# A change to a kernel

A Trainium2 kernel in Tile for eight cores. Each change is traced through the code before it is run; then its result is given, and at the end why.

## The inputs

From the reference program:

~~~python
kernel_name = 'mk_xattn_ffn_d1_seqx_r4_e438a9'
~~~

The reference program's inputs, by name, type and shape, before any split over the cores:

~~~text
x: bfloat16 [8, 512, 256]
ctx_1024: bfloat16 [8, 512, 256]
L0_xattn_Wq: bfloat16 [256, 256]
L0_xattn_bq: bfloat16 [256]
L0_xattn_Wk: bfloat16 [256, 256]
L0_xattn_bk: bfloat16 [256]
L0_xattn_Wv: bfloat16 [256, 256]
L0_xattn_bv: bfloat16 [256]
L0_xattn_gamma: bfloat16 [256]
L0_xattn_beta: bfloat16 [256]
L0_ffn_gate_w: bfloat16 [8, 256]
L0_ffn_expert_w: bfloat16 [8, 256, 256]
~~~

## The kernel

This version passes the check below.

~~~python
from concourse import bass, mybir
BF = mybir.dt.bfloat16
F32 = mybir.dt.float32
I32 = mybir.dt.int32
U32 = mybir.dt.uint32
ALU = mybir.AluOpType
AF = mybir.ActivationFunctionType
ET = mybir.EngineType
def input_shard_spec():
    sp = (("core_a", "core_b", "hbm"), None, None)
    return {"x": sp, "ctx_1024": sp}
def kernel(tc, ins, outs):
    nc = tc.nc
    with (
        tc.sbuf_pool(name="const", bufs=1) as cp,
        tc.sbuf_pool(name="work", bufs=2) as wp,
        tc.sbuf_pool(name="ptile", bufs=8) as pp,
        tc.psum_pool(name="psum", bufs=1) as sp,
        tc.manual_schedule(),
    ):
        _body(tc, nc, ins, outs[0], cp, wp, pp, sp)
def _body(tc, nc, ins, out, cp, wp, pp, sp):
    x, ctx = ins["x"], ins["ctx_1024"]
    x_sb = cp.tile([128, 4, 256], BF, name="x_sb")
    ctxT = cp.tile([128, 2, 512], BF, name="ctxT")
    wk = cp.tile([128, 2, 256], BF, name="wk")
    wq = cp.tile([128, 2, 256], BF, name="wq")
    wvT = cp.tile([128, 2, 256], BF, name="wvT")
    weT = cp.tile([128, 2, 2048], BF, name="weT")
    rows = cp.tile([1, 2, 16, 2, 16], BF, name="rows")
    bvb = cp.tile([128, 256], BF, name="bvb")
    wkD = cp.tile([128, 2, 16, 2, 16], BF, name="wkD")
    wqD = cp.tile([128, 2, 16, 2, 16], BF, name="wqD")
    gb = cp.tile([128, 2, 256], BF, name="gb")
    gw = cp.tile([8, 256], BF, name="gw")
    xr = x[0].rearrange("(c p) f -> p c f", p=128)
    nc.sync.dma_start(out=x_sb[:, 0, :], in_=xr[:, 0, :])
    nc.scalar.dma_start(out=wk[:], in_=ins["L0_xattn_Wk"][:, :].rearrange("(b p) i -> p b i", p=128))
    nc.sync.dma_start_transpose(out=ctxT[:], in_=ctx[0])
    nc.scalar.dma_start(out=wq[:], in_=ins["L0_xattn_Wq"][:, :].rearrange("(b p) i -> p b i", p=128))
    nc.scalar.dma_start(out=x_sb[:, 1, :], in_=xr[:, 1, :])
    nc.sync.dma_start_transpose(out=wvT[:], in_=ins["L0_xattn_Wv"][:, :])
    nc.sync.dma_start_transpose(out=weT[:], in_=ins["L0_ffn_expert_w"][:, :, :].rearrange("e f h -> (e f) h"))
    one1 = cp.tile([128, 128], BF, name="one1")
    onesm = cp.tile([128, 512], BF, name="onesm")
    ident = cp.tile([128, 128], BF, name="ident")
    negI = cp.tile([128, 128], BF, name="negI")
    iota8 = cp.tile([128, 8], F32, name="iota8")
    iotai = cp.tile([128, 8], I32, name="iotai")
    V = cp.tile([128, 4, 16, 32], BF, name="V")
    xb = cp.tile([128, 4, 256], BF, name="xb")
    st1 = cp.tile([128, 4, 6], F32, name="st1")
    mv1 = cp.tile([128, 4, 2], F32, name="mv1")
    rs1 = cp.tile([128, 4], F32, name="rs1")
    xn = cp.tile([128, 4, 256], BF, name="xn")
    KT = cp.tile([128, 4, 512], BF, name="KT")
    QT = cp.tile([128, 4, 512], BF, name="QT")
    xnT = cp.tile([128, 2, 512], BF, name="xnT")
    biasc = cp.tile([128, 8], F32, name="biasc")
    gT = cp.tile([128, 2, 8], BF, name="gT")
    warm = cp.tile([1, 1], F32, name="warm")
    mhalf = cp.tile([128, 4], F32, name="mhalf")
    chk = cp.tile([128, 4], F32, name="chk")
    okc = cp.tile([128, 4], F32, name="okc")
    o3 = cp.tile([128, 258], BF, name="o3")
    ev3 = cp.tile([128, 8, 258], BF, name="ev3")
    okm = cp.tile([128, 1], BF, name="okm")
    flag = cp.tile([1, 1], I32, name="flag")
    nc.vector.memset(one1[:], 1.0)
    nc.vector.memset(onesm[:], 1.0)
    nc.vector.memset(mhalf[:], -0.5)
    nc.scalar.activation(out=warm[:], in_=one1[0:1, 0:1], func=AF.Exp)
    nc.gpsimd.dma_start(out=rows[:, 0], in_=ins["L0_xattn_bk"][:].rearrange("(h d) -> h d", d=16).unsqueeze(1).to_broadcast([16, 2, 16]).unsqueeze(0))
    nc.gpsimd.dma_start(out=rows[:, 1], in_=ins["L0_xattn_bq"][:].rearrange("(h d) -> h d", d=16).unsqueeze(1).to_broadcast([16, 2, 16]).unsqueeze(0))
    nc.gpsimd.affine_select(out=ident[:], in_=one1[:], compare_op=ALU.is_equal, fill=0.0, base=0, pattern=[[-1, 128]], channel_multiplier=1)
    nc.gpsimd.dma_start(out=x_sb[:, 2:4, :], in_=xr[:, 2:4, :])
    nc.gpsimd.dma_start(out=bvb[:], in_=ins["L0_xattn_bv"][:].unsqueeze(0).to_broadcast([128, 256]))
    nc.vector.memset(V[:].rearrange("p a b c -> p (a b c)").bitcast(U32), 0)
    def rstd(dst, var):
        nc.vector.tensor_scalar_add(dst, var, 1e-5)
        nc.gpsimd.tensor_tensor(out=dst, in0=dst, in1=mhalf[:, 0 : dst.shape[1]], op=ALU.pow)
    def ln1a(cs):
        for c in cs:
            nc.vector.bn_stats(st1[:, c, :], x_sb[:, c, :])
        for c in cs:
            nc.vector.bn_aggr(mv1[:, c, :], st1[:, c, :])
        lo, hi = cs[0], cs[-1] + 1
        rstd(rs1[:, lo:hi], mv1[:, lo:hi, 1])
    def ln1b(c):
        nc.vector.tensor_scalar(out=xn[:, c, :], in0=x_sb[:, c, :], scalar1=mv1[:, c, 0:1], scalar2=rs1[:, c : c + 1], op0=ALU.subtract, op1=ALU.mult)
    def wdup(ps, dst, src, h0, h1, eng):
        n = (h1 - h0) * 32
        b0 = h0 // 8
        for kb in range(2):
            nc.tensor.matmul(
                ps[:, kb * n : (kb + 1) * n],
                lhsT=src[:, b0, kb * 128 : (kb + 1) * 128],
                rhs=ident[:, 16 * (h0 - 8 * b0) : 16 * (h1 - 8 * b0)].rearrange("p (h d) -> p h d", d=16).unsqueeze(2).to_broadcast([128, h1 - h0, 2, 16]),
                start=True, stop=True, skip_group_check=True,
            )
        if eng is None:
            return
        sv = ps[:, 0 : 2 * n].rearrange("p (k m) -> p k m", k=2)
        dv = dst[:, :, h0:h1].rearrange("p k h j d -> p k (h j d)")
        if eng == "act":
            nc.scalar.activation(out=dv, in_=sv, func=AF.Copy)
        else:
            nc.vector.tensor_copy(dv, sv)
    def bank(i, shape=(128, 512), dt=F32):
        return sp.tile(list(shape), dt, name="b%d" % i, offset=2048 * i)
    def wdev(ps, dst, c):
        nc.vector.tensor_copy(dst[:, :, 4 * c : 4 * c + 4].rearrange("p k h j d -> p k (h j d)"), ps[:, 0:256].rearrange("p (k m) -> p k m", k=2))
    def dup(ap, c):
        return ap[:, 4 * c : 4 * c + 4].rearrange("p h j d -> p (h j d)")
    def dummy(k, n=512, ps=None):
        ps = ps or bank(6)
        for _ in range(k):
            nc.tensor.matmul(ps[:, 0:n], lhsT=onesm[:, 0:128], rhs=onesm[:, 0:n], start=True, stop=True, skip_group_check=True)
    def biases(bps):
        for i in range(2):
            for c in range(4):
                j = 4 * i + c
                nc.tensor.matmul(bps[:, j : j + 1], lhsT=dup(rows[:, i], c), rhs=onesm[0:1, 0:1], start=True, stop=True, skip_group_check=True)
        nc.vector.tensor_copy(biasc[:], bps[:, 0:8])
    def xtr(b, cs):
        n = len(cs) * 128
        ps = bank(b, [128, 2, 256], BF)
        for i, c in enumerate(cs):
            for kb in range(2):
                nc.tensor.transpose(ps[:, kb, i * 128 : (i + 1) * 128], xn[:, c, kb * 128 : (kb + 1) * 128], ident[:])
        nc.vector.tensor_copy(xnT[:, :, cs[0] * 128 : (cs[-1] + 1) * 128], ps[:, :, 0:n])
    pairs = [(0, (0, 1, 2, 3), qq) for qq in range(4)]
    pairs += [(c, (2 * kp, 2 * kp + 1), qh) for c in range(1, 4) for qh in range(2) for kp in range(2)]
    NP = len(pairs)
    def qk(t, S, hls):
        c, kcs, qq = t
        w = 512 // len(kcs)
        for kk, kc in enumerate(kcs):
            for hl in hls:
                o = (hl % 2) * 512 + kk * w
                dst = S[hl // 2][:, o : o + w]
                src = QT[32 * hl : 32 * hl + 32, c, :]
                if c:
                    dst = dst.rearrange("p (q r) -> p q r", r=32)
                    src = src.rearrange("p (r q) -> p q r", q=16)[:, 8 * qq : 8 * qq + 8, :]
                else:
                    src = src[:, qq * 128 : (qq + 1) * 128]
                nc.tensor.matmul(dst, lhsT=KT[32 * hl : 32 * hl + 32, c, kc * 128 : (kc + 1) * 128], rhs=src, start=True, stop=True, skip_group_check=True, tile_position=(32 * hl, 0))
    ring = [0]
    def stile(j=None):
        if j is None:
            j = ring[0] = (ring[0] + 1) % 3
        return sp.tile([128, 1024], F32, name="S%d" % j, offset=4096 * j)
    def ex(S):
        P = pp.tile([128, 1024], BF, name="P")
        nc.scalar.activation(out=P[:], in_=S[:], func=AF.Exp, scale=0.5, bias=-24.0)
        return P
    def pv(acc, P, t):
        c, kcs, qq = t
        w = 512 // len(kcs)
        for kk, kc in enumerate(kcs):
            for hl in range(4):
                o = (hl % 2) * 512 + kk * w
                nc.tensor.matmul(acc[32 * hl : 32 * hl + 32, qq * w : (qq + 1) * w], lhsT=V[:, kc, 4 * c + hl, :], rhs=P[hl // 2][:, o : o + w], start=kc == 0, stop=kc == 3, tile_position=(0, 32 * hl), skip_group_check=True)
    def state(c):
        d = dict(
            zt=wp.tile([128, 16, 32], F32, name="zt"),
            rec=wp.tile([128, 16], F32, name="rec"),
            y=wp.tile([128, 256], BF, name="y"),
            s1=wp.tile([128, 12], F32, name="s1"),
            m1=wp.tile([128, 2], F32, name="m1"),
            r1=wp.tile([128, 1], F32, name="r1"),
            t=wp.tile([128, 256], F32, name="t"),
            x2=wp.tile([128, 256], BF, name="x2"),
            s2=wp.tile([128, 6], F32, name="s2"),
            m2=wp.tile([128, 2], F32, name="m2"),
            r2=wp.tile([128, 1], F32, name="r2"),
            sc=wp.tile([128, 8], F32, name="sc"),
            mx=wp.tile([128, 8], F32, name="mx"),
            ix=wp.tile([128, 8], U32, name="ix"),
            oh=wp.tile([128, 8], F32 if c >= 2 else BF, name="ohl" if c >= 2 else "oh"),
            xT=wp.tile([128, 2, 128], BF, name="xT"),
            o=wp.tile([128, 256], BF, name="o"),
            sm=wp.tile([128, 1], BF, name="sm"),
            nt=wp.tile([128, 256], BF, name="nt"),
            h=wp.tile([128, 256], BF, name="h"),
            xs=wp.tile([128, 256], F32, name="xs"),
            gj=wp.tile([128, 16], F32, name="gj"),
        )
        return d
    def z1(c, d, acc, h):
        zt, rec = d["zt"], d["rec"]
        q = slice(8 * h, 8 * h + 8)
        if c == 0:
            if h == 0:
                nc.vector.transpose(zt[:], acc[:].rearrange("p (r q) -> p q r", q=16))
        else:
            nc.vector.transpose(zt[:, q, :], acc[:, 256 * h : 256 * h + 256].rearrange("p (q r) -> p q r", r=32))
        nc.vector.reciprocal(rec[:, q], zt[:, q, 16])
    def z2(c, d, h, eng):
        zt, rec, y = d["zt"], d["rec"], d["y"]
        q = slice(8 * h, 8 * h + 8)
        f = slice(128 * h, 128 * h + 128)
        eng.tensor_tensor(out=zt[:, q, 0:16], in0=zt[:, q, 0:16], in1=rec[:, q].unsqueeze(2).to_broadcast([128, 8, 16]), op=ALU.mult)
        eng.tensor_tensor(out=y[:, f].rearrange("p (q d) -> p q d", d=16), in0=zt[:, q, 0:16], in1=xn[:, c, f].rearrange("p (q d) -> p q d", d=16), op=ALU.add)
    def z3(d, h):
        nc.vector.bn_stats(d["s1"][:, 6 * h : 6 * h + 6], d["y"][:, 128 * h : 128 * h + 128])
    def stat1(d):
        nc.vector.bn_aggr(d["m1"][:], d["s1"][:])
        rstd(d["r1"][:], d["m1"][:, 1:2])
    def guard(c, d):
        nc.vector.scalar_tensor_tensor(out=d["gj"][:], in0=d["zt"][:, :, 16], scalar=d["m1"][:, 1:2], in1=d["rec"][:], op0=ALU.add, op1=ALU.add, accum_out=chk[:, c : c + 1])
    def guard_row():
        nc.vector.tensor_scalar(out=okc[:], in0=chk[:], scalar1=1e30, scalar2=None, op0=ALU.is_le)
        with nc.allow_low_precision(reason="0 or 1"):
            nc.vector.tensor_reduce(out=o3[:, 256:258], in_=okc[:].unsqueeze(1).to_broadcast([128, 2, 4]), axis=mybir.AxisListType.X, op=ALU.min)
    def x2_pool(c, d):
        nc.vector.tensor_scalar(out=d["nt"][:], in0=d["y"][:], scalar1=d["m1"][:, 0:1], scalar2=d["r1"][:], op0=ALU.subtract, op1=ALU.mult)
        nc.gpsimd.tensor_tensor(out=d["t"][:], in0=d["nt"][:], in1=gb[:, 0, :], op=ALU.mult)
        nc.gpsimd.tensor_tensor(out=d["x2"][:], in0=d["t"][:], in1=xb[:, c, :], op=ALU.add)
    def x2_t(d):
        nc.vector.scalar_tensor_tensor(out=d["t"][:], in0=d["y"][:], scalar=d["m1"][:, 0:1], in1=gb[:, 0, :], op0=ALU.subtract, op1=ALU.mult)
    def x2_dve(c, d, acc_sum):
        with nc.allow_low_precision(reason="row sum feeds a bf16 matmul operand"):
            nc.vector.scalar_tensor_tensor(out=d["x2"][:], in0=d["t"][:], scalar=d["r1"][:], in1=xb[:, c, :], op0=ALU.mult, op1=ALU.add, accum_out=d["sm"][:] if acc_sum else None)
    def stat2(d):
        nc.vector.bn_stats(d["s2"][:], d["x2"][:])
        nc.vector.bn_aggr(d["m2"][:], d["s2"][:])
        rstd(d["r2"][:], d["m2"][:, 1:2])
    def hnorm(d):
        nc.vector.tensor_scalar(out=d["h"][:], in0=d["x2"][:], scalar1=d["m2"][:, 0:1], scalar2=d["r2"][:], op0=ALU.subtract, op1=ALU.mult)
        nc.gpsimd.tensor_tensor(out=d["xs"][:], in0=d["x2"][:], in1=d["h"][:], op=ALU.add)
    def htr(d):
        tp = bank(7, [128, 2, 128], BF)
        for kb in range(2):
            nc.tensor.transpose(tp[:, kb, :], d["h"][:, kb * 128 : (kb + 1) * 128], ident[:])
        nc.vector.tensor_copy(d["xT"][:], tp[:])
    def gate(d, gps):
        for kb in range(2):
            nc.tensor.matmul(gps, lhsT=d["xT"][:, kb, :], rhs=gT[:, kb, :], start=kb == 0, stop=kb == 1, skip_group_check=True)
        nc.vector.tensor_copy(d["sc"][:], gps)
        nc.vector.max(d["mx"][:], d["sc"][:])
        nc.vector.max_index(d["ix"][:], d["mx"][:], d["sc"][:])
        nc.vector.tensor_scalar(out=d["oh"][:], in0=iota8[:], scalar1=d["ix"][:, 0:1], scalar2=None, op0=ALU.is_equal)
    def ohb_mm(d, n):
        m = bank(7)
        for i in range(4):
            e = 4 * n + i
            nc.tensor.matmul(m[:, i * 128 : (i + 1) * 128], lhsT=d["oh"][:, e : e + 1].to_broadcast([128, 128]), rhs=ident[:], start=True, stop=True, skip_group_check=True)
        d["ohb"] = m
        if n == 0:
            d["xm"] = wp.tile([128, 2, 8, 128], BF, name="xm")
    def ohb_tt(d, n):
        for kb in range(2):
            nc.vector.tensor_tensor(
                out=d["xm"][:, kb, 4 * n : 4 * n + 4, :],
                in0=d["ohb"][:].rearrange("p (e q) -> p e q", e=4),
                in1=d["xT"][:, kb, :].unsqueeze(1).to_broadcast([128, 4, 128]),
                op=ALU.mult,
            )
    def experts_m(d, es):
        if 0 in es:
            d["sel"] = bank(7)[:, 0:256]
        for e in es:
            for kb in range(2):
                nc.tensor.matmul(d["sel"], lhsT=d["xm"][:, kb, e, :], rhs=weT[:, kb, e * 256 : (e + 1) * 256], start=e == 0 and kb == 0, stop=e == 7 and kb == 1, skip_group_check=True)
    def out_h(d):
        nc.vector.tensor_tensor(out=d["o"][:], in0=d["sel"], in1=d["xs"][:], op=ALU.add)
    def exp_mm(d, n, e_):
        for kb in range(2):
            nc.tensor.matmul(e_, lhsT=d["xT"][:, kb, :], rhs=weT[:, kb, n * 512 : (n + 1) * 512], start=kb == 0, stop=kb == 1, skip_group_check=True)
    def exp_sel(d, n, e_, eng):
        tmp = d["tmp%d" % n] = wp.tile([128, 2, 256], BF, name="tmp%d" % n)
        if eng == "act":
            for i in range(2):
                e = 2 * n + i
                nc.scalar.activation(out=tmp[:, i, :], in_=e_[:, i * 256 : (i + 1) * 256], func=AF.Copy, scale=d["oh"][:, e : e + 1])
        else:
            nc.vector.tensor_tensor(out=tmp[:], in0=e_.rearrange("p (e f) -> p e f", e=2), in1=d["oh"][:, 2 * n : 2 * n + 2].unsqueeze(2).to_broadcast([128, 2, 256]), op=ALU.mult)
    def exp_acc(d, n, sel, start, stop):
        for i in range(2):
            nc.tensor.matmul(sel, lhsT=ident[:], rhs=d["tmp%d" % n][:, i, :], start=start and i == 0, stop=stop and i == 1, skip_group_check=True)
    def send(c, d):
        every = wp.tile([128, 8, 256], BF, name="every")
        with tc.collective(replica_groups=[list(range(8))], shared_outs=[every[:]], sems=1) as cc:
            (recv,) = cc.sems
            cc.remote_dma_broadcast_einops(every[:], d["o"][:], remote_sem=recv, repeat="R p f -> S p R f")
            cc.wait_inc(recv, 16, acquire=[every[:]])
        nc.sync.dma_start(out=out[:, c * 128 : (c + 1) * 128, :].rearrange("r p f -> p r f"), in_=every[:])
    def wd(ps, dst, src, c, eng="dve"):
        wdup(ps, dst, src, 4 * c, 4 * c + 4, eng)
    def mbank():
        return bank(7)
    def kmm(i, c, ps, o=0, n=512):
        w, src = ((wkD, ctxT), (wqD, xnT))[i]
        for kb in range(2):
            nc.tensor.matmul(ps[:, 0:n], lhsT=dup(w[:, kb], c), rhs=src[:, kb, o : o + n], start=kb == 0, stop=kb == 1, skip_group_check=True)
    def kev(i, c, ps, o=0, n=512, eng="dve"):
        dst = (KT, QT)[i][:, c, o : o + n]
        bias = biasc[:, 4 * i + c : 4 * i + c + 1]
        if eng == "act":
            nc.scalar.activation(out=dst, in_=ps[:, 0:n], func=AF.Identity, bias=bias, scale=1.0)
        else:
            nc.vector.tensor_scalar(out=dst, in0=ps[:, 0:n], scalar1=bias, scalar2=None, op0=ALU.add)
    def vmm(kc, ps):
        for kb in range(2):
            nc.tensor.matmul(ps, lhsT=ctxT[:, kb, kc * 128 : (kc + 1) * 128], rhs=wvT[:, kb, :], start=kb == 0, stop=kb == 1, skip_group_check=True)
    def vev(kc, ps):
        nc.vector.tensor_tensor(out=V[:, kc, :, 0:16], in0=ps.rearrange("p (h d) -> p h d", h=16), in1=bvb[:].rearrange("p (h d) -> p h d", h=16), op=ALU.add)
    dummy(4)
    ln1a([0])
    wps = bank(4)
    wd(wps, wkD, wk, 0, "act")
    dummy(2)
    ln1b(0)
    biases(bank(7))
    nc.vector.bn_stats(st1[:, 1, :], x_sb[:, 1, :])
    xtr(3, [0])
    wps = bank(5)
    wd(wps, wqD, wq, 0, "act")
    b0, b1, b2 = bank(0), bank(1), bank(2)
    kmm(0, 0, b0, 0, 256)
    kev(0, 0, b0, 0, 256, "act")
    nc.vector.bn_stats(st1[:, 2, :], x_sb[:, 2, :])
    nc.vector.bn_aggr(mv1[:, 1, :], st1[:, 1, :])
    rstd(rs1[:, 1:2], mv1[:, 1:2, 1])
    kmm(0, 0, b1, 256, 256)
    kmm(1, 0, b2, 0, 128)
    kev(1, 0, b2, 0, 128)
    kev(0, 0, b1, 256, 256, "act")
    ln1b(1)
    S = [stile(0), stile(1)]
    qk(pairs[0], S, (0, 1))
    qk(pairs[0], S, (2, 3))
    nc.gpsimd.dma_start(out=gb[:, 0, :], in_=ins["L0_xattn_gamma"][:].unsqueeze(0).to_broadcast([128, 256]))
    nc.vector.bn_stats(st1[:, 3, :], x_sb[:, 3, :])
    for c in (2, 3):
        nc.vector.bn_aggr(mv1[:, c, :], st1[:, c, :])
    xtr(4, [1])
    rstd(rs1[:, 2:4], mv1[:, 2:4, 1])
    b5 = bank(5)
    dummy(2, 512, b5)
    kmm(1, 0, b5, 128, 128)
    kev(1, 0, b5, 128, 128)
    nc.gpsimd.dma_start(out=gb[:, 1, :], in_=ins["L0_xattn_beta"][:].unsqueeze(0).to_broadcast([128, 256]))
    dummy(2, 512)
    ln1b(2)
    ln1b(3)
    nc.gpsimd.dma_start(out=gw[:], in_=ins["L0_ffn_gate_w"][:, :])
    nc.gpsimd.iota(iotai[:], [[1, 8]], base=0, channel_multiplier=0)
    T = {}
    D = {}
    accs = {}
    Ps = {}
    def do_pv(k):
        c = pairs[k][0]
        if c not in accs:
            accs[c] = bank(6)
        pv(accs[c], Ps[k], pairs[k])
    def slot(n):
        if n == 0:
            T["wk"] = bank(7)
            wd(T["wk"], wkD, wk, 1, None)
            T["wq"] = bank(4)
            wd(T["wq"], wqD, wq, 1, None)
        elif n == 1:
            xtr(6, [2, 3])
            wdev(T["wk"], wkD, 1)
            T["m"] = bank(5)
            kmm(1, 0, T["m"], 256, 256)
            kev(1, 0, T["m"], 256, 256)
        elif n == 2:
            wdev(T["wq"], wqD, 1)
            T["k"] = bank(6)
            kmm(0, 1, T["k"])
        elif n == 3:
            kev(0, 1, T["k"])
            T["q"] = bank(7)
            kmm(1, 1, T["q"])
        elif n == 4:
            kev(1, 1, T["q"])
            T["v0"] = bank(4)
            vmm(0, T["v0"][:, 0:256])
            vmm(1, T["v0"][:, 256:512])
        elif n == 5:
            vev(0, T["v0"][:, 0:256])
            vev(1, T["v0"][:, 256:512])
            T["v1"] = bank(7)
            vmm(2, T["v1"][:, 0:256])
            vmm(3, T["v1"][:, 256:512])
            nc.vector.memset(V[:, :, :, 16:17], 1.0)
        elif n == 6:
            vev(2, T["v1"][:, 0:256])
            vev(3, T["v1"][:, 256:512])
            for c in range(4):
                nc.gpsimd.tensor_tensor(out=xb[:, c, :], in0=x_sb[:, c, :], in1=gb[:, 1, :], op=ALU.add)
        elif n == 7:
            do_pv(0)
            T["m"] = bank(7)
            wd(T["m"], wkD, wk, 2)
            nc.vector.tensor_copy(iota8[:], iotai[:])
            nc.vector.tensor_scalar(out=negI[:], in0=ident[:], scalar1=-1.0 / 256.0, scalar2=None, op0=ALU.mult)
        elif n == 8:
            do_pv(1)
            do_pv(2)
            T["m"] = bank(7)
            wd(T["m"], wqD, wq, 2)
        elif n == 9:
            do_pv(3)
            T["m"] = bank(7)
            kmm(0, 2, T["m"])
            kev(0, 2, T["m"])
        elif n == 10:
            d = D[0] = state(0)
            z1(0, d, accs[0], 0)
            z1(0, d, accs[0], 1)
            z2(0, d, 0, nc.gpsimd)
            z2(0, d, 1, nc.gpsimd)
            T["m"] = bank(7)
            kmm(1, 2, T["m"])
            kev(1, 2, T["m"])
        elif n == 11:
            do_pv(4)
            T["m"] = bank(7)
            wd(T["m"], wkD, wk, 3)
        elif n == 12:
            do_pv(5)
            z3(D[0], 0)
            z3(D[0], 1)
            stat1(D[0])
            T["m"] = bank(7)
            wd(T["m"], wqD, wq, 3)
        elif n == 13:
            D[1] = state(1)
            z1(1, D[1], accs[1], 0)
            T["m"] = bank(7)
            kmm(0, 3, T["m"])
            x2_pool(0, D[0])
            z2(1, D[1], 0, nc.gpsimd)
            kev(0, 3, T["m"])
        elif n == 14:
            do_pv(6)
            T["m"] = bank(7)
            kmm(1, 3, T["m"])
            kev(1, 3, T["m"])
        elif n == 15:
            stat2(D[0])
            z3(D[1], 0)
            gps = bank(7)
            for b in range(2):
                nc.tensor.matmul(gps[:, b * 8 : b * 8 + 8], lhsT=gw[:, b * 128 : (b + 1) * 128], rhs=ident[0:8, 0:8], start=True, stop=True, skip_group_check=True)
            nc.vector.tensor_copy(gT[:], gps[:, 0:16].rearrange("p (b e) -> p b e", b=2))
        elif n == 16:
            do_pv(7)
            hnorm(D[0])
            z1(1, D[1], accs[1], 1)
            z2(1, D[1], 1, nc.gpsimd)
        elif n == 17:
            htr(D[0])
        elif n == 18:
            do_pv(8)
            gate(D[0], bank(7)[:, 0:8])
            z3(D[1], 1)
            stat1(D[1])
        elif n == 19:
            guard(0, D[0])
            ohb_mm(D[0], 0)
            ohb_tt(D[0], 0)
            x2_pool(1, D[1])
        elif n == 20:
            do_pv(9)
            D[2] = state(2)
            z1(2, D[2], accs[2], 0)
            z2(2, D[2], 0, nc.gpsimd)
        elif n == 21:
            ohb_mm(D[0], 1)
            ohb_tt(D[0], 1)
            stat2(D[1])
        elif n == 22:
            do_pv(10)
            z3(D[2], 0)
            hnorm(D[1])
            experts_m(D[0], range(0, 3))
        elif n == 23:
            experts_m(D[0], range(3, 8))
        elif n == 24:
            do_pv(11)
            out_h(D[0])
            send(0, D[0])
            z1(2, D[2], accs[2], 1)
            htr(D[1])
            z2(2, D[2], 1, nc.vector)
            z3(D[2], 1)
            stat1(D[2])
        elif n == 25:
            gate(D[1], bank(7)[:, 0:8])
            guard(1, D[1])
            guard(2, D[2])
            x2_t(D[2])
            x2_dve(2, D[2], False)
        elif n == 26:
            do_pv(12)
            ohb_mm(D[1], 0)
            ohb_tt(D[1], 0)
        elif n == 27:
            stat2(D[2])
            ohb_mm(D[1], 1)
            ohb_tt(D[1], 1)
        elif n == 28:
            do_pv(13)
            D[3] = state(3)
            z1(3, D[3], accs[3], 0)
            z2(3, D[3], 0, nc.gpsimd)
            hnorm(D[2])
            experts_m(D[1], range(0, 3))
        elif n == 29:
            experts_m(D[1], range(3, 8))
        elif n == 30:
            do_pv(14)
            out_h(D[1])
            send(1, D[1])
            htr(D[2])
            z3(D[3], 0)
        elif n == 31:
            gate(D[2], bank(7)[:, 0:8])
    for k in range(NP):
        nS = None
        early_ = k < 3
        P0 = ex(S[0])
        if k + 1 < NP:
            if early_:
                nS = [stile(0), stile(1)]
            else:
                if k == 3:
                    ring[0] = 1
                nS = [stile(), stile()]
            qk(pairs[k + 1], nS, (0, 1) if early_ else (0, 1, 2, 3))
        slot(2 * k)
        P1 = ex(S[1])
        if early_:
            qk(pairs[k + 1], nS, (2, 3))
        Ps[k] = (P0, P1)
        S = nS
        slot(2 * k + 1)
    d2, d3 = D[2], D[3]
    do_pv(15)
    z1(3, d3, accs[3], 1)
    z2(3, d3, 1, nc.vector)
    z3(d3, 1)
    stat1(d3)
    x2_t(d3)
    b2 = [bank(2), bank(3), bank(4), bank(5)]
    sel2 = bank(2 + 4 - 6)
    for n in range(4):
        exp_mm(d2, n, b2[n][:])
        exp_sel(d2, n, b2[n][:], "act")
    x2_dve(3, d3, True)
    guard(3, d3)
    guard_row()
    for n in range(4):
        exp_acc(d2, n, sel2[:, 0:256], n == 0, n == 3)
    m = mbank()
    for kb in range(2):
        sl = m[:, kb * 128 : (kb + 1) * 128]
        nc.tensor.matmul(sl, lhsT=d3["x2"][:, kb * 128 : (kb + 1) * 128], rhs=ident[:], start=True, stop=False, skip_group_check=True)
        nc.tensor.matmul(sl, lhsT=d3["sm"][:].to_broadcast([128, 128]), rhs=negI[:], start=False, stop=True, skip_group_check=True)
    nc.vector.tensor_copy(d3["xT"][:], m[:, 0:256].rearrange("p (k q) -> p k q", k=2))
    d2["sel"] = sel2[:, 0:256]
    out_h(d2)
    b3 = [bank(2), bank(3), bank(4), bank(5)]
    gate(d3, mbank()[:, 0:8])
    stat2(d3)
    send(2, d2)
    sel = bank(1)[:, 0:256]
    nc.tensor.matmul(sel, lhsT=ident[:], rhs=d3["x2"][:], start=True, stop=False, skip_group_check=True)
    for n in range(4):
        exp_mm(d3, n, b3[n][:])
        exp_sel(d3, n, b3[n][:], ("dve", "act")[n % 2])
    for n in range(4):
        exp_acc(d3, n, sel, False, n == 3)
    mr = wp.tile([128, 1], F32, name="mr")
    xq = wp.tile([128, 256], BF, name="xq")
    nc.vector.tensor_tensor(out=mr[:], in0=d3["m2"][:, 0:1], in1=d3["r2"][:], op=ALU.mult)
    nc.vector.tensor_scalar(out=xq[:], in0=d3["x2"][:], scalar1=mr[:], scalar2=None, op0=ALU.subtract)
    nc.vector.scalar_tensor_tensor(out=o3[:, 0:256], in0=sel, scalar=d3["r2"][:], in1=xq[:], op0=ALU.mult, op1=ALU.add)
    with tc.collective(replica_groups=[list(range(8))], shared_outs=[ev3[:]], sems=1) as cc:
        (recv,) = cc.sems
        cc.remote_dma_broadcast_einops(ev3[:], o3[:], remote_sem=recv, repeat="R p f -> S p R f")
        cc.wait_inc(recv, 16, acquire=[ev3[:]])
    nc.sync.dma_start(out=out[:, 384:512, :].rearrange("r p f -> p r f"), in_=ev3[:, :, 0:256])
    with nc.allow_low_precision(reason="0 or 1"):
        nc.vector.tensor_reduce(out=okm[:], in_=ev3[:, :, 256], axis=mybir.AxisListType.X, op=ALU.min)
    fps = bank(7)[0:1, 0:1]
    nc.tensor.matmul(fps, lhsT=okm[:], rhs=onesm[:, 0:1], start=True, stop=True, skip_group_check=True)
    nc.vector.tensor_scalar(out=flag[:], in0=fps, scalar1=127.5, scalar2=None, op0=ALU.is_lt)
    fv = nc.values_load(flag[:], min_val=0, max_val=1)
    QTf = QT[:].rearrange("p c q -> p (c q)")
    KTf = KT[:].rearrange("p c q -> p (c q)")
    xnf = xn[:].rearrange("p c f -> p (c f)")
    xbf = xb[:].rearrange("p c f -> p (c f)")
    def exact_chunk(c, V2, oall):
        Qc = wp.tile([128, 512], BF, name="e_q")
        Kc = wp.tile([128, 512], BF, name="e_k")
        Vc = wp.tile([128, 4, 128], BF, name="e_v")
        nc.gpsimd.tensor_copy(Qc[:], QTf[:, bass.ds(c * 512, 512)])
        nc.gpsimd.tensor_copy(Kc[:], KTf[:, bass.ds(c * 512, 512)])
        nc.gpsimd.tensor_copy(Vc[:], V2[:].rearrange("p k h d -> p k (h d)")[:, :, bass.ds(c * 128, 128)])
        acc = bank(6)
        for hl in range(4):
            g = slice(32 * hl, 32 * hl + 32)
            for qt in range(4):
                S = bank(qt % 2)
                nc.tensor.matmul(S[:], lhsT=Qc[g, qt * 128 : (qt + 1) * 128], rhs=Kc[g, :], start=True, stop=True, skip_group_check=True, tile_position=(32 * hl, 0))
                s_ok = wp.tile([128, 512], F32, name="e_ok")
                okn = wp.tile([128, 512], I32, name="e_okn")
                mxr = wp.tile([128, 1], F32, name="e_mx")
                P = wp.tile([128, 512], BF, name="e_p")
                PT = wp.tile([128, 4, 128], BF, name="e_pt")
                nc.gpsimd.memset(s_ok[:], float("-inf"))
                s_sb = wp.tile([128, 512], F32, name="e_s")
                nc.scalar.activation(out=s_sb[:], in_=S[:], func=AF.Copy)
                nc.vector.tensor_tensor(out=okn[:], in0=s_sb[:], in1=s_sb[:], op=ALU.is_equal)
                nc.vector.copy_predicated(s_ok[:], okn[:], s_sb[:])
                nc.vector.tensor_reduce(out=mxr[:], in_=s_ok[:], axis=mybir.AxisListType.X, op=ALU.max)
                nc.gpsimd.tensor_scalar(out=mxr[:], in0=mxr[:], scalar1=-0.5, scalar2=None, op0=ALU.mult)
                nc.scalar.activation(out=P[:], in_=s_ok[:], func=AF.Exp, bias=mxr[:], scale=0.5)
                tp = bank(2 + qt % 2, [128, 4, 128], BF)
                for kc in range(4):
                    nc.tensor.transpose(tp[:, kc, :], P[:, kc * 128 : (kc + 1) * 128], ident[:])
                nc.vector.tensor_copy(PT[:], tp[:])
                for kc in range(4):
                    nc.tensor.matmul(acc[g, qt * 128 : (qt + 1) * 128], lhsT=Vc[:, kc, g], rhs=PT[:, kc, :], start=kc == 0, stop=kc == 3, tile_position=(0, 32 * hl), skip_group_check=True)
        d = state(3)
        zt, rec, y = d["zt"], d["rec"], d["y"]
        za = wp.tile([128, 16, 16], F32, name="e_za")
        zb = wp.tile([128, 16, 16], F32, name="e_zb")
        zok = wp.tile([128, 16, 16], I32, name="e_zok")
        nc.vector.transpose(zt[:], acc[:].rearrange("p (r q) -> p q r", q=16))
        nc.vector.reciprocal(rec[:], zt[:, :, 16])
        nc.vector.tensor_tensor(out=za[:], in0=zt[:, :, 0:16], in1=rec[:].unsqueeze(2).to_broadcast([128, 16, 16]), op=ALU.mult)
        nc.vector.tensor_tensor(out=zok[:], in0=za[:], in1=za[:], op=ALU.is_equal)
        nc.gpsimd.memset(zb[:], 0.0)
        nc.vector.copy_predicated(zb[:], zok[:], za[:])
        nc.vector.tensor_tensor(out=y[:], in0=zb[:].rearrange("p q d -> p (q d)"), in1=xnf[:, bass.ds(c * 256, 256)], op=ALU.add)
        z3(d, 0)
        z3(d, 1)
        stat1(d)
        x2_t(d)
        nc.vector.scalar_tensor_tensor(out=d["x2"][:], in0=d["t"][:], scalar=d["r1"][:], in1=xbf[:, bass.ds(c * 256, 256)], op0=ALU.mult, op1=ALU.add)
        stat2(d)
        hnorm(d)
        htr(d)
        gate(d, bank(7)[:, 0:8])
        d["oh"] = wp.tile([128, 8], BF, name="oh")
        nc.vector.tensor_scalar(out=d["oh"][:], in0=iota8[:], scalar1=d["ix"][:, 0:1], scalar2=None, op0=ALU.is_equal)
        for n in range(2):
            ohb_mm(d, n)
            ohb_tt(d, n)
        experts_m(d, range(8))
        nc.vector.tensor_tensor(out=oall[:, bass.ds(c * 256, 256)], in0=d["sel"], in1=d["xs"][:], op=ALU.add)
    with tc.If(fv != 0, preferred_fallthrough_block=False):
        V2 = cp.tile([128, 4, 16, 32], BF, name="V2")
        vok = cp.tile([128, 4, 16, 32], mybir.dt.int16, name="vok")
        oall = cp.tile([128, 1024], BF, name="oall")
        eall = cp.tile([128, 8, 1024], BF, name="eall")
        nc.vector.tensor_tensor(out=vok[:], in0=V[:], in1=V[:], op=ALU.is_equal)
        nc.vector.memset(V2[:].rearrange("p a b c -> p (a b c)").bitcast(U32), 0)
        nc.vector.copy_predicated(V2[:], vok[:], V[:])
        with tc.For_i(0, 4, 1) as c:
            exact_chunk(c, V2, oall)
        with tc.collective(replica_groups=[list(range(8))], shared_outs=[eall[:]], sems=1) as cc:
            (recv,) = cc.sems
            cc.remote_dma_broadcast_einops(eall[:], oall[:], remote_sem=recv, repeat="R p f -> S p R f")
            cc.wait_inc(recv, 16, acquire=[eall[:]])
        for c in range(4):
            nc.sync.dma_start(out=out[:, c * 128 : (c + 1) * 128, :].rearrange("r p f -> p r f"), in_=eall[:, :, c * 256 : (c + 1) * 256])
~~~

## The check

Each version is built for the chip and then run in the instruction-level simulator with its race detector on. The run must end, and the outputs must be finite and agree with the reference within bounds. A version can fail by a data race, a semaphore race, a deadlock, NaN or inf, wrong values, a read of memory that it has not written, or a refusal by the build. The simulator fills memory that was never written with NaN and refuses most reads of bytes that still belong to an earlier tile. Tile gives a tile its slot at its first write; tiles of one tag take their slots in the order in which the code first writes them, while other ready work may be reordered; a deadlock over slots is found when the kernel is built. The race detector takes semaphore waits and drains, with what follows from them, as order. Queue order serves between TensorE's matmuls and transposes, except in the row-tile case below; on another engine it does not order a compute instruction's write after an earlier compute instruction's read, whatever the distance. It also counts as data races, when nothing orders them, two engines on one PSUM bank and 32-partition quadrant, reads included; two matmuls from different row tiles of one tiling mode into one bank and quadrant; and two Pool instructions in which different Q7 cores both read or both write the same 16 partitions, the cores being counted from each operand's start partition. A wait on an engine's compute instruction covers its earlier compute instructions. Most reads of SBUF or PSUM bytes last written under another tensor's name are refused, padding included.

## Change 1, to the kernel above

~~~diff
--- before.py
+++ after.py
@@ -63,7 +63,8 @@
     chk = cp.tile([128, 4], F32, name="chk")
     okc = cp.tile([128, 4], F32, name="okc")
     o3 = cp.tile([128, 258], BF, name="o3")
-    ev3 = cp.tile([128, 8, 258], BF, name="ev3")
+    everys = [cp.tile([128, 8, 258 if c == 3 else 256], BF, name="ev%d" % c) for c in range(4)]
+    ev3 = everys[3]
     okm = cp.tile([128, 1], BF, name="okm")
     flag = cp.tile([1, 1], I32, name="flag")
     nc.vector.memset(one1[:], 1.0)
@@ -180,7 +181,7 @@
             ix=wp.tile([128, 8], U32, name="ix"),
             oh=wp.tile([128, 8], F32 if c >= 2 else BF, name="ohl" if c >= 2 else "oh"),
             xT=wp.tile([128, 2, 128], BF, name="xT"),
-            o=wp.tile([128, 256], BF, name="o"),
+            o=wp.tile([128, 256], BF, name="o%d" % c),
             sm=wp.tile([128, 1], BF, name="sm"),
             nt=wp.tile([128, 256], BF, name="nt"),
             h=wp.tile([128, 256], BF, name="h"),
@@ -230,8 +231,8 @@
     def hnorm(d):
         nc.vector.tensor_scalar(out=d["h"][:], in0=d["x2"][:], scalar1=d["m2"][:, 0:1], scalar2=d["r2"][:], op0=ALU.subtract, op1=ALU.mult)
         nc.gpsimd.tensor_tensor(out=d["xs"][:], in0=d["x2"][:], in1=d["h"][:], op=ALU.add)
-    def htr(d):
-        tp = bank(7, [128, 2, 128], BF)
+    def htr(d, b=7):
+        tp = bank(b, [128, 2, 128], BF)
         for kb in range(2):
             nc.tensor.transpose(tp[:, kb, :], d["h"][:, kb * 128 : (kb + 1) * 128], ident[:])
         nc.vector.tensor_copy(d["xT"][:], tp[:])
@@ -242,25 +243,23 @@
         nc.vector.max(d["mx"][:], d["sc"][:])
         nc.vector.max_index(d["ix"][:], d["mx"][:], d["sc"][:])
         nc.vector.tensor_scalar(out=d["oh"][:], in0=iota8[:], scalar1=d["ix"][:, 0:1], scalar2=None, op0=ALU.is_equal)
-    def ohb_mm(d, n):
-        m = bank(7)
-        for i in range(4):
-            e = 4 * n + i
-            nc.tensor.matmul(m[:, i * 128 : (i + 1) * 128], lhsT=d["oh"][:, e : e + 1].to_broadcast([128, 128]), rhs=ident[:], start=True, stop=True, skip_group_check=True)
-        d["ohb"] = m
-        if n == 0:
+    def ohb_mm(d, es):
+        if 0 in es:
+            d["ohb"] = bank(7, [128, 8, 128], BF)
             d["xm"] = wp.tile([128, 2, 8, 128], BF, name="xm")
+        for e in es:
+            nc.tensor.transpose(d["ohb"][:, e, :], d["oh"][:, e : e + 1].to_broadcast([128, 128]), ident[:])
     def ohb_tt(d, n):
         for kb in range(2):
             nc.vector.tensor_tensor(
                 out=d["xm"][:, kb, 4 * n : 4 * n + 4, :],
-                in0=d["ohb"][:].rearrange("p (e q) -> p e q", e=4),
+                in0=d["ohb"][:, 4 * n : 4 * n + 4, :],
                 in1=d["xT"][:, kb, :].unsqueeze(1).to_broadcast([128, 4, 128]),
                 op=ALU.mult,
             )
-    def experts_m(d, es):
+    def experts_m(d, es, b=7):
         if 0 in es:
-            d["sel"] = bank(7)[:, 0:256]
+            d["sel"] = bank(b)[:, 0:256]
         for e in es:
             for kb in range(2):
                 nc.tensor.matmul(d["sel"], lhsT=d["xm"][:, kb, e, :], rhs=weT[:, kb, e * 256 : (e + 1) * 256], start=e == 0 and kb == 0, stop=e == 7 and kb == 1, skip_group_check=True)
@@ -280,13 +279,11 @@
     def exp_acc(d, n, sel, start, stop):
         for i in range(2):
             nc.tensor.matmul(sel, lhsT=ident[:], rhs=d["tmp%d" % n][:, i, :], start=start and i == 0, stop=stop and i == 1, skip_group_check=True)
-    def send(c, d):
-        every = wp.tile([128, 8, 256], BF, name="every")
-        with tc.collective(replica_groups=[list(range(8))], shared_outs=[every[:]], sems=1) as cc:
-            (recv,) = cc.sems
-            cc.remote_dma_broadcast_einops(every[:], d["o"][:], remote_sem=recv, repeat="R p f -> S p R f")
-            cc.wait_inc(recv, 16, acquire=[every[:]])
-        nc.sync.dma_start(out=out[:, c * 128 : (c + 1) * 128, :].rearrange("r p f -> p r f"), in_=every[:])
+    def send(c, o, eng):
+        ev = everys[c]
+        cc.remote_dma_broadcast_einops(ev[:], o[:], remote_sem=cc.sems[c], repeat="R p f -> S p R f")
+        cc.wait_inc(cc.sems[c], 16, acquire=[ev[:]])
+        eng.dma_start(out=out[:, c * 128 : (c + 1) * 128, :].rearrange("r p f -> p r f"), in_=ev[:, :, 0:256])
     def wd(ps, dst, src, c, eng="dve"):
         wdup(ps, dst, src, 4 * c, 4 * c + 4, eng)
     def mbank():
@@ -348,6 +345,8 @@
     ln1b(3)
     nc.gpsimd.dma_start(out=gw[:], in_=ins["L0_ffn_gate_w"][:, :])
     nc.gpsimd.iota(iotai[:], [[1, 8]], base=0, channel_multiplier=0)
+    cctx = tc.collective(replica_groups=[list(range(8))], shared_outs=[e[:] for e in everys], sems=4)
+    cc = cctx.__enter__()
     T = {}
     D = {}
     accs = {}
@@ -411,45 +410,45 @@
             kmm(0, 2, T["m"])
             kev(0, 2, T["m"])
         elif n == 10:
+            T["m"] = bank(7)
+            kmm(1, 2, T["m"])
+            kev(1, 2, T["m"])
             d = D[0] = state(0)
             z1(0, d, accs[0], 0)
             z1(0, d, accs[0], 1)
             z2(0, d, 0, nc.gpsimd)
             z2(0, d, 1, nc.gpsimd)
-            T["m"] = bank(7)
-            kmm(1, 2, T["m"])
-            kev(1, 2, T["m"])
         elif n == 11:
             do_pv(4)
             T["m"] = bank(7)
             wd(T["m"], wkD, wk, 3)
         elif n == 12:
             do_pv(5)
+            T["m"] = bank(7)
+            wd(T["m"], wqD, wq, 3)
             z3(D[0], 0)
             z3(D[0], 1)
             stat1(D[0])
-            T["m"] = bank(7)
-            wd(T["m"], wqD, wq, 3)
         elif n == 13:
+            T["m"] = bank(7)
+            kmm(0, 3, T["m"])
+            kev(0, 3, T["m"])
             D[1] = state(1)
             z1(1, D[1], accs[1], 0)
-            T["m"] = bank(7)
-            kmm(0, 3, T["m"])
             x2_pool(0, D[0])
             z2(1, D[1], 0, nc.gpsimd)
-            kev(0, 3, T["m"])
         elif n == 14:
             do_pv(6)
             T["m"] = bank(7)
             kmm(1, 3, T["m"])
             kev(1, 3, T["m"])
         elif n == 15:
-            stat2(D[0])
-            z3(D[1], 0)
             gps = bank(7)
             for b in range(2):
                 nc.tensor.matmul(gps[:, b * 8 : b * 8 + 8], lhsT=gw[:, b * 128 : (b + 1) * 128], rhs=ident[0:8, 0:8], start=True, stop=True, skip_group_check=True)
             nc.vector.tensor_copy(gT[:], gps[:, 0:16].rearrange("p (b e) -> p b e", b=2))
+            stat2(D[0])
+            z3(D[1], 0)
         elif n == 16:
             do_pv(7)
             hnorm(D[0])
@@ -464,65 +463,58 @@
             stat1(D[1])
         elif n == 19:
             guard(0, D[0])
-            ohb_mm(D[0], 0)
-            ohb_tt(D[0], 0)
             x2_pool(1, D[1])
         elif n == 20:
             do_pv(9)
+            ohb_mm(D[0], range(8))
+            ohb_tt(D[0], 0)
+            ohb_tt(D[0], 1)
+        elif n == 21:
             D[2] = state(2)
             z1(2, D[2], accs[2], 0)
             z2(2, D[2], 0, nc.gpsimd)
-        elif n == 21:
-            ohb_mm(D[0], 1)
-            ohb_tt(D[0], 1)
-            stat2(D[1])
         elif n == 22:
             do_pv(10)
+            stat2(D[1])
+            experts_m(D[0], (0, 1))
+        elif n == 23:
+            experts_m(D[0], (2, 3))
             z3(D[2], 0)
-            hnorm(D[1])
-            experts_m(D[0], range(0, 3))
-        elif n == 23:
-            experts_m(D[0], range(3, 8))
         elif n == 24:
             do_pv(11)
+            experts_m(D[0], (4, 5))
+            hnorm(D[1])
+        elif n == 25:
+            experts_m(D[0], (6, 7))
+            z1(2, D[2], accs[2], 1)
+            z2(2, D[2], 1, nc.vector)
+        elif n == 26:
+            do_pv(12)
             out_h(D[0])
-            send(0, D[0])
-            z1(2, D[2], accs[2], 1)
-            htr(D[1])
-            z2(2, D[2], 1, nc.vector)
+            send(0, D[0]["o"], nc.sync)
             z3(D[2], 1)
             stat1(D[2])
-        elif n == 25:
-            gate(D[1], bank(7)[:, 0:8])
-            guard(1, D[1])
-            guard(2, D[2])
+        elif n == 27:
+            htr(D[1])
             x2_t(D[2])
-            x2_dve(2, D[2], False)
-        elif n == 26:
-            do_pv(12)
-            ohb_mm(D[1], 0)
-            ohb_tt(D[1], 0)
-        elif n == 27:
-            stat2(D[2])
-            ohb_mm(D[1], 1)
-            ohb_tt(D[1], 1)
         elif n == 28:
             do_pv(13)
+            gate(D[1], bank(7)[:, 0:8])
+            x2_dve(2, D[2], False)
+        elif n == 29:
+            stat2(D[2])
             D[3] = state(3)
             z1(3, D[3], accs[3], 0)
             z2(3, D[3], 0, nc.gpsimd)
-            hnorm(D[2])
-            experts_m(D[1], range(0, 3))
-        elif n == 29:
-            experts_m(D[1], range(3, 8))
         elif n == 30:
             do_pv(14)
-            out_h(D[1])
-            send(1, D[1])
-            htr(D[2])
+            ohb_mm(D[1], range(8))
+            hnorm(D[2])
+            ohb_tt(D[1], 0)
+            ohb_tt(D[1], 1)
+        elif n == 31:
+            htr(D[2], 4)
             z3(D[3], 0)
-        elif n == 31:
-            gate(D[2], bank(7)[:, 0:8])
     for k in range(NP):
         nS = None
         early_ = k < 3
@@ -545,36 +537,46 @@
     d2, d3 = D[2], D[3]
     do_pv(15)
     z1(3, d3, accs[3], 1)
+    gate(d2, bank(7)[:, 0:8])
     z2(3, d3, 1, nc.vector)
     z3(d3, 1)
     stat1(d3)
     x2_t(d3)
-    b2 = [bank(2), bank(3), bank(4), bank(5)]
-    sel2 = bank(2 + 4 - 6)
+    for c in range(1, 4):
+        guard(c, D[c])
+    guard_row()
+    b2 = [bank(0), bank(1), bank(2), bank(3)]
     for n in range(4):
         exp_mm(d2, n, b2[n][:])
         exp_sel(d2, n, b2[n][:], "act")
+    experts_m(D[1], range(8), 5)
     x2_dve(3, d3, True)
-    guard(3, d3)
-    guard_row()
-    for n in range(4):
+    sel2 = bank(4)
+    for n in range(2):
         exp_acc(d2, n, sel2[:, 0:256], n == 0, n == 3)
     m = mbank()
     for kb in range(2):
         sl = m[:, kb * 128 : (kb + 1) * 128]
         nc.tensor.matmul(sl, lhsT=d3["x2"][:, kb * 128 : (kb + 1) * 128], rhs=ident[:], start=True, stop=False, skip_group_check=True)
         nc.tensor.matmul(sl, lhsT=d3["sm"][:].to_broadcast([128, 128]), rhs=negI[:], start=False, stop=True, skip_group_check=True)
+    out_h(D[1])
+    send(1, D[1]["o"], nc.sync)
     nc.vector.tensor_copy(d3["xT"][:], m[:, 0:256].rearrange("p (k q) -> p k q", k=2))
+    gate(d3, bank(6)[:, 0:8])
+    stat2(d3)
+    b3 = [bank(0), bank(1), bank(2), bank(3)]
+    sel = bank(5)[:, 0:256]
+    nc.tensor.matmul(sel, lhsT=ident[:], rhs=d3["x2"][:], start=True, stop=False, skip_group_check=True)
+    exp_mm(d3, 0, b3[0][:])
+    exp_mm(d3, 1, b3[1][:])
+    for n in range(2, 4):
+        exp_acc(d2, n, sel2[:, 0:256], n == 0, n == 3)
     d2["sel"] = sel2[:, 0:256]
     out_h(d2)
-    b3 = [bank(2), bank(3), bank(4), bank(5)]
-    gate(d3, mbank()[:, 0:8])
-    stat2(d3)
-    send(2, d2)
-    sel = bank(1)[:, 0:256]
-    nc.tensor.matmul(sel, lhsT=ident[:], rhs=d3["x2"][:], start=True, stop=False, skip_group_check=True)
+    send(2, d2["o"], nc.sync)
+    exp_mm(d3, 2, b3[2][:])
+    exp_mm(d3, 3, b3[3][:])
     for n in range(4):
-        exp_mm(d3, n, b3[n][:])
         exp_sel(d3, n, b3[n][:], ("dve", "act")[n % 2])
     for n in range(4):
         exp_acc(d3, n, sel, False, n == 3)
@@ -583,11 +585,8 @@
     nc.vector.tensor_tensor(out=mr[:], in0=d3["m2"][:, 0:1], in1=d3["r2"][:], op=ALU.mult)
     nc.vector.tensor_scalar(out=xq[:], in0=d3["x2"][:], scalar1=mr[:], scalar2=None, op0=ALU.subtract)
     nc.vector.scalar_tensor_tensor(out=o3[:, 0:256], in0=sel, scalar=d3["r2"][:], in1=xq[:], op0=ALU.mult, op1=ALU.add)
-    with tc.collective(replica_groups=[list(range(8))], shared_outs=[ev3[:]], sems=1) as cc:
-        (recv,) = cc.sems
-        cc.remote_dma_broadcast_einops(ev3[:], o3[:], remote_sem=recv, repeat="R p f -> S p R f")
-        cc.wait_inc(recv, 16, acquire=[ev3[:]])
-    nc.sync.dma_start(out=out[:, 384:512, :].rearrange("r p f -> p r f"), in_=ev3[:, :, 0:256])
+    send(3, o3, nc.sync)
+    cctx.__exit__(None, None, None)
     with nc.allow_low_precision(reason="0 or 1"):
         nc.vector.tensor_reduce(out=okm[:], in_=ev3[:, :, 256], axis=mybir.AxisListType.X, op=ALU.min)
     fps = bank(7)[0:1, 0:1]
@@ -653,9 +652,9 @@
         gate(d, bank(7)[:, 0:8])
         d["oh"] = wp.tile([128, 8], BF, name="oh")
         nc.vector.tensor_scalar(out=d["oh"][:], in0=iota8[:], scalar1=d["ix"][:, 0:1], scalar2=None, op0=ALU.is_equal)
-        for n in range(2):
-            ohb_mm(d, n)
-            ohb_tt(d, n)
+        ohb_mm(d, range(8))
+        ohb_tt(d, 0)
+        ohb_tt(d, 1)
         experts_m(d, range(8))
         nc.vector.tensor_tensor(out=oall[:, bass.ds(c * 256, 256)], in0=d["sel"], in1=d["xs"][:], op=ALU.add)
     with tc.If(fv != 0, preferred_fallthrough_block=False):
~~~

### Trace

1. The hunks in order.
- `ev3` becomes `everys[3]`, beside three [128, 8, 256] BF tiles in the const pool.
- `o` gets the tag `o0`..`o3` per chunk.
- `htr` and `experts_m` take a bank argument.
- `ohb_mm` becomes eight transposes into one BF tile [128, 8, 128] in bank 7, and `ohb_tt` reads half of it.
- `send` uses `cc.sems[c]` of one collective with four semaphores, entered before the loop and left after `send(3, ...)`.
- Slots 10, 12, 13 and 15 put projection work ahead of chunk work.
- Slots 19 to 31 are re-timed. `guard(1)` and `guard(2)` leave slot 25, and `htr(D[2], 4)` uses bank 4.
- The tail gains `gate(d2)`, all three remaining guards, `experts_m(D[1], range(8), 5)` and `send(1)`. Its banks become 0 to 3 for the expert products, with 4, 5 and 6 for sums and the gate.
- `exact_chunk` calls `ohb_mm` once.

2. Transposes in `ohb_mm`. The output tile is 8 × 128 × 2 = 2048 bytes, exactly one bank. The operand `d["oh"]` is BF for D[0], D[1] and the exact path, the same dtype as the output; D[2] and D[3], whose `oh` is F32, never call it. Row j of block e receives `oh[p, e]` at column p, as the removed matmul gave. The Trainium skill's PSUM page says a transpose of 2-byte elements writes pairs as whole words, and each lands correctly for unit step, even length and aligned start. Block e starts at byte 256e with length 128, so this holds.

3. Is the transpose's clearing of written-bits harmful? It clears bank 7's bits, while `experts_m` starts its group with `start=e == 0 and kb == 0` and accumulates under its own flags afterwards. For D[0] the group runs over slots 22 to 25 in bank 7. Nothing else in those slots takes bank 7: slot 24 has `do_pv(11)` in bank 6 and `hnorm`, slot 25 has `z1`. `out_h(D[0])` reads in slot 26, and `htr(D[1])` takes bank 7 in slot 27. The group stays whole.

4. Banks at the end. `stile` puts S0 in banks 0-1, S1 in 2-3, S2 in 4-5. From k = 3 the ring gives pair 4 (2, 0), pair 5 (1, 2), pair 6 (0, 1), with period three; so pair 13 is (2, 0), pair 14 (1, 2), pair 15 (0, 1). S2 is last read by the second `ex` of k = 14, so `htr(D[2], 4)` in slot 31 follows its release. In the tail banks 0 to 3 are free after the `ex` calls of k = 15. `experts_m(D[1], ..., 5)` is read by `out_h(D[1])` before `sel = bank(5)` is written. `gate(d3, bank(6))` follows `z1(3, d3, accs[3], 1)`. No bank is asked for before its earlier reader.

5. Send buffers. Each chunk has its own `everys[c]`, its own `o` tag and its own semaphore, each counted to 16 once. Growth is three times 4 KiB in const, against the two 4 KiB slots of `every` removed. `send(3, o3, nc.sync)` moves 258 columns and stores the first 256, as before. `cc` is rebound only in the later `If` block, after every `send`.

6. Rotating tags in `state`, pool `work` with `bufs=2`. For `xT`: D[2] is first written in slot 31, D[0]'s last read is in slot 20; D[3] is first written in the tail after D[1]'s last read, `ohb_tt(D[1], 1)` in slot 30. For `xs`: D[2] in slot 30, D[0]'s last read in slot 26. For `h`: D[2] in slot 30, D[0]'s read in slot 17. These close. `xm` has only D[0] and D[1] before the branch.

7. Tags `zt` and `rec` need the moved guards. `guard` has `in0=d["zt"][:, :, 16]`, `scalar=d["m1"][:, 1:2]` and `in1=d["rec"][:]`. So each chunk's `zt`, `rec` and `m1` live until its guard. Chunk 0: `guard(0, D[0])` in slot 19, and D[2].zt is first written by `z1(2, D[2], accs[2], 0)` in slot 21. That closes.

8. Chunk 1: D[1].zt is first written in slot 13 and, with D[2].zt, fills both slots. D[3].zt is first written by `z1(3, D[3], accs[3], 0)` in slot 29 and needs D[1]'s slot. D[1].zt's last reader is `guard(1, D[1])`, now in `for c in range(1, 4): guard(c, D[c])`, after `do_pv(15)`, `z1(3, d3, accs[3], 1)` and `stat1(d3)`. Before the change it was in slot 25, ahead of slot 28's write. Now the write in slot 29 waits for the release of a tile whose last reader comes later on the same vector engine.

9. Could `guard(1)` be issued earlier and free the slot? It depends on nothing of chunk 3: only D[1].zt, D[1].rec, D[1].m1, D[1].gj and its own column of `chk`. A scheduler that lifts ready work could rescue it. The kernel opens `tc.manual_schedule()`, whose name and use point to issue in the written order; there the vector queue stands at `z1(3, ...)` with the guard behind it. `rec` repeats the same cycle in the same slot, since `nc.vector.reciprocal(rec[:, q], ...)` for D[3] needs D[1].rec. `m1` repeats it in the tail: `stat1(d3)` writes D[3].m1 before `guard(1)` reads D[1].m1.

10. Remaining places. The reordering in slots 10 to 15 keeps each bank 7 tile's write and read together. In slot 15 `gT` is written before the gate of slot 18. In the exact path `ohb_mm(d, range(8))` allocates `ohb` and `xm` anew on each call. The split `exp_acc(d2)`, n = 0, 1 then 2, 3, keeps bank 4 to itself, and `sel` in bank 5 is a different bank.

11. Weighing. Banks, dtypes and semaphores hold. The slot cycle on `zt`, then `rec` and `m1`, is met at build, on every schedule that keeps the written order; the one doubt is whether the builder lifts `guard(1)`. The forecast is a deadlock over the two `zt` slots.

Verdict before the run: it deadlocks (chance of passing: 13 in 100).

### Result

The version deadlocked.

~~~text
concourse.bass_interp.DeadlockException: Deadlock detected!
Tile zt_914 (needed by I-936, InstStreamTranspose from kernel.py::199) is waiting for a slot of tag 'zt' (without tag= or offset=, a tile's tag is its name) of pool 'work' (bufs=2); all of that tag's slots are held by zt_576, zt_746.
If the tiles on a line above must be live at the same time, raise bufs= for their tag or give some of them another tag.
Core 0, ins I-937, InstReciprocal from kernel.py::200 deadlocked waiting for instruction I-936, InstStreamTranspose from kernel.py::199 to complete in instruction I-937
Core 0, ins I-938, InstTensorTensor from kernel.py::205 deadlocked waiting for instruction I-936, InstStreamTranspose from kernel.py::199 to complete in instruction I-938
Core 0, ins I-938, InstTensorTensor from kernel.py::205 deadlocked waiting for instruction I-937, InstReciprocal from kernel.py::200 to complete in instruction I-938
Core 0, ins I-939, InstTensorTensor from kernel.py::206 deadlocked waiting for instruction I-936, InstStreamTranspose from kernel.py::199 to complete in instruction I-939
Core 0, ins I-939, InstTensorTensor from kernel.py::206 deadlocked waiting for instruction I-938, InstTensorTensor from kernel.py::205 to complete in instruction I-939
Core 0, ins I-942, InstMatmult from kernel.py::165 deadlocked waiting for instruction I-936, InstStreamTranspose from kernel.py::199 to complete in instruction I-942
Core 0, ins I-943, InstMatmult from kernel.py::165 deadlocked waiting for instruction I-936, InstStreamTranspose from kernel.py::199 to complete in instruction I-943
Core 0, ins I-943, InstMatmult from kernel.py::165 deadlocked waiting for instruction I-942, InstMatmult from kernel.py::165 to start in instruction I-943
Core 0, ins I-944, InstMatmult from kernel.py::165 d
~~~

## Trying a fix

Step 8 found it. Tile `zt_914`, needed by I-936 at line 199, is D[3]'s; `zt_576` and `zt_746` are D[1]'s and D[2]'s. While these tags are shared with `bufs=2`, `guard(1)` must precede slot 29's write; placing it in slot 28 also frees `rec` and `m1`, which step 9 names.

~~~diff
--- before.py
+++ after.py
@@ -502,4 +502,5 @@
             gate(D[1], bank(7)[:, 0:8])
             x2_dve(2, D[2], False)
+            guard(1, D[1])
         elif n == 29:
             stat2(D[2])
@@ -543,5 +544,5 @@
     stat1(d3)
     x2_t(d3)
-    for c in range(1, 4):
+    for c in range(2, 4):
         guard(c, D[c])
     guard_row()
~~~

`guard(1)` needs only D[1]'s `zt`, `rec` and `m1`, complete since slot 18, so slot 29 finds a free slot. `gj` still goes in chunk order and `guard_row` still follows all four guards. The patch adds no tile. The other tags and the banks close in written order. The remaining risk is what the build hid: the simulated run of the broadcast-input transposes and of one collective with four sends held open. A pass is likely. Chance of passing: 80 in 100.

The patched version passed the check.

The run confirms that freeing D[1]'s slot before slot 29 ends the deadlock, and that the broadcast-input transposes and the four-send collective pass the check; the patched version was not run on a chip. The patch cures the fault. It gives up one part of the change, the move of `guard(1)` to the tail: that guard again stands on the vector queue inside the pair loop. `guard(2)` and `guard(3)` stay in the tail.

## Why change 1 failed

A third tile of a tag with `bufs=2` waits until a holder is released, and a tile is released after its last accessor. `guard` reads `d["zt"][:, :, 16]`, so it ends the tile's life. In the passing kernel `guard(1, D[1])` in slot 25 preceded chunk 3's first write in slot 28, and that order protected the tag.

On a chip. The build stops while the instructions are being ordered, so no program exists and nothing reaches a chip.

The trace in hindsight. The forecast was right. Steps 7 and 8 decided it. One false count, beside the verdict, is in step 1: "The tail gains `gate(d2)`, all three remaining guards". `guard(3, d3)` already stood in the tail, so it gained two, `guard(1)` and `guard(2)`. Step 9 guessed from the name `tc.manual_schedule()` that written order is kept; the result settles that `guard(1)` was not lifted ahead of the write. The `rec` and `m1` cycles it named did not show in a run of their own, since `zt` stops first; they follow from the code, and the patched version has neither.

To carry over. When a late reader such as a check on old tiles is moved later, compare its new place with the first write of the tile that comes `bufs` tiles later under the same tag, counted in the order of first writes, for every tile it reads.
